# A change to a kernel

A Trainium2 kernel in Tile for eight cores. Each change is traced through the code before it is run; then its result is given, and at the end why.

## The inputs

From the reference program:

~~~python
kernel_name = 'mk_decoder_postln_d1_seqx_r8_316893'
~~~

The reference program's inputs, by name, type and shape, before any split over the cores:

~~~text
x: bfloat16 [4, 256, 256]
ctx_1024: bfloat16 [4, 256, 128]
L0_attn_weight_qkv: bfloat16 [768, 256]
L0_attn_weight_out: bfloat16 [256, 256]
L0_xattn_in_proj_w: bfloat16 [256, 128]
L0_xattn_conv_w: bfloat16 [256, 4]
L0_xattn_conv_b: bfloat16 [256]
L0_xattn_x_proj_w: bfloat16 [40, 256]
L0_xattn_dt_proj_w: bfloat16 [256, 8]
L0_xattn_dt_proj_b: bfloat16 [256]
L0_xattn_A_log: bfloat16 [256, 16]
L0_xattn_D: bfloat16 [256]
L0_ffn_w_gate: bfloat16 [1024, 256]
L0_ffn_w_up: bfloat16 [1024, 256]
L0_ffn_w_down: bfloat16 [256, 1024]
~~~

## The kernel

This version passes the check below. Lines that stand in the diff are not repeated here, as marked.

~~~python
import ml_dtypes
import numpy as np
import concourse.bass as bass
import concourse.tile as tile
from concourse import mybir
from concourse.libnrt import (
    PhysicalAddress,
    get_dma_mask_from_physical,
    logical_to_physical_core_id,
)
F32 = mybir.dt.float32
BF = mybir.dt.bfloat16
F16 = mybir.dt.float16
ACTF = mybir.ActivationFunctionType
OP = mybir.AluOpType
AX = mybir.AxisListType
PSUM = bass.MemoryType.PSUM
MAGIC = 1536.0
NEG = -1.0e30
def input_shard_spec():
    return {
        "x": (None, "hbm", None),
        "ctx_1024": (("core_a", "core_b"), None, None),
        "L0_xattn_dt_proj_w": ("hbm", None),
        "L0_xattn_dt_proj_b": ("hbm",),
        "L0_xattn_A_log": ("hbm", None),
        "L0_xattn_D": ("hbm",),
        "L0_ffn_w_gate": (("core_a", "core_b", "hbm"), None),
        "L0_ffn_w_up": (("core_a", "core_b", "hbm"), None),
        "L0_ffn_w_down": (None, ("core_a", "core_b", "hbm")),
    }
def _peer(arm, rank):
    base = arm.logical - arm.logical % 8
    phys = logical_to_physical_core_id(base + rank, arm.node_id_4, trn_type="TRN2")
    return PhysicalAddress.from_phys(phys), get_dma_mask_from_physical(arm.pa.phys, phys)
def kernel(tc, ins, outs):
    nc = tc.nc
    out = outs[0]
    pe, act, dve, pool, sp = nc.tensor, nc.scalar, nc.vector, nc.gpsimd, nc.sync
    core = np.arange(8)
    tab = np.zeros((8, 128, 8), np.float32)
    tab[:, :, 0] = (core % 2 == 0)[:, None]
    tab[:, :, 1] = (core % 2 == 1)[:, None]
    for m in range(4):
# ... lines 45 to 53 stand in the diff
        tc.tile_pool(name="wk", bufs=4) as wk,
        tc.tile_pool(name="pm", bufs=3, space=PSUM) as pm,
        tc.tile_pool(name="pt", bufs=2, space=PSUM) as pt,
        tc.tile_pool(name="py", bufs=1, space=PSUM) as py,
        tc.manual_schedule(),
    ):
        def S(shape, dt, name):
            return sb.tile(shape, dt, name=name)
        def M(shape, dt):
            return pm.tile(shape, dt, name="m")
        ctx = S([128, 2, 128], BF, "ctx")
        ipw = S([128, 2, 128], BF, "ipw")
        cw = S([128, 2, 4], BF, "cw")
        cb = S([128, 2], BF, "cb")
        xpw = S([40, 256], BF, "xpw")
        dtw = S([128, 8], BF, "dtw")
        dtb = S([128, 1], BF, "dtb")
        alog = S([128, 16], BF, "alog")
        dd = S([128, 1], BF, "dd")
        tabs = S([128, 8], F32, "tabs")
        xt = S([128, 4, 256], BF, "xt")
        xb = S([128, 256], BF, "xb")
        wqkv = S([128, 6, 256], BF, "wqkv")
        wo = S([128, 2, 256], BF, "wo")
        wff = S([128, 3, 256], BF, "wff")
        gath = S([128, 7, 256], BF, "gath")
        wz = S([128, 256], BF, "wz")
# ... lines 81 to 92 stand in the diff
        lnep = S([128, 1], F32, "lnep")
        cinv = S([1, 128], F32, "cinv")
        psum_mine = S([2, 4], F32, "psum_mine")
        dAs = [S([128, 2, 256], F32, f"dA{i}") for i in range(3)]
        y = py.tile([128, 512], F32, name="y")
        def warm(n):
            for _ in range(n):
                pe.matmul(y[:, 256:512], lhsT=wz[:, 0:128], rhs=wz[:], start=True, stop=True)
# ... lines 101 to 106 stand in the diff
        dve.memset(psum_mine[:], 0.0)
        dve.memset(ones[:], 1.0)
# ... lines 109 to 118 stand in the diff
            pool.dma_start(out=cb[:], in_=ins["L0_xattn_conv_b"].rearrange("(a p) -> p a", p=128))
# ... lines 120 to 143 stand in the diff
        rx = S([128, 128], BF, "rx")
        x3 = S([128, 256], BF, "x3")
        ysz = S([128, 256], BF, "ysz")
        with tc.collective(
            replica_groups=[list(range(8))],
            shared_outs=[psum_all[:], wall[:], rx[:], gath[:]],
            sems=5,
        ) as cc:
            cbf = S([128, 2], F32, "cbf")
            dtbf = S([128, 1], F32, "dtbf")
            ddf = S([128, 1], F32, "ddf")
# ... lines 155 to 188 stand in the diff
            xbT = S([128, 2, 128], BF, "xbT")
            def tx(a, eng):
                m = M([128, 512], BF)
                for l in range(4):
                    pe.transpose(m[:, l * 128:(l + 1) * 128], xt[:, l, a * 128:(a + 1) * 128], ident[:])
                return lambda: eng(xT[:, a].rearrange("p l n -> p (l n)"), m[:])
            def tw(a, eng):
                m = M([128, 512], BF)
                for f in range(4):
                    pe.transpose(m[:, f * 128:(f + 1) * 128], wqkv[:, f, a * 128:(a + 1) * 128], ident[:])
                return lambda: eng(wT[:, a, 0:512], m[:])
            def F(n):
                return pt.tile([128, 2, 256], F32, name=n)
            ta = [F("ra"), F("ru")]
# ... lines 203 to 222 stand in the diff
            pe.transpose(ms[0:8, 128:256], dtw[:], ident[:])
            xpT = S([128, 2, 40], BF, "xpT")
            dtwT = S([8, 128], BF, "dtwT")
            bcw = S([128, 2, 2, 8, 16], BF, "bcw")
            dve.tensor_copy(dtwT[:], ms[0:8, 128:256])
            dve.tensor_copy(xpT[:].rearrange("p a k -> p (a k)"), ms[:, 0:80])
            u = S([128, 2, 256], BF, "u")
            for a in range(2):
                for k in range(4):
# ... lines 232 to 315 stand in the diff
                for a in range(2):
                    for f in range(2):
                        pe.transpose(m[:, a, f * 128:(f + 1) * 128], wqkv[:, 4 + f, a * 128:(a + 1) * 128], ident[:])
                return lambda: eng(wT[:, :, 512:768], m[:])
            def two(eng):
                m = M([128, 512], BF)
                for f in range(2):
                    for o in range(2):
                        pe.transpose(m[:, (f * 2 + o) * 128:(f * 2 + o + 1) * 128], wo[:, o, f * 128:(f + 1) * 128], ident[:])
                return lambda: eng(woT[:].rearrange("p f e -> p (f e)"), m[:])
            s = S([128, 4, 16], F32, "s")
            mx = S([128, 16], F32, "mx")
            def score():
                m = M([128, 4, 16], F32)
                pe.matmul(m[:], lhsT=ones[0:1, 0:128], rhs=tabs[0:1, 2:6].unsqueeze(2).to_broadcast([1, 4, 16]), start=True, stop=False)
                for l in range(4):
                    for f in range(2):
                        pe.matmul(m[:, l, f * 8:(f + 1) * 8], lhsT=prod[:, f, l, :], rhs=selw[:, 120:128], start=False, stop=(l == 3 and f == 1))
                return m
            def smax(m):
                dve.tensor_reduce(mx[:], m[:].rearrange("p m h -> p h m"), axis=AX.X, op=OP.max)
                dve.tensor_tensor(s[:], m[:], mx[:].unsqueeze(1).to_broadcast([128, 4, 16]), op=OP.subtract)
                act.activation(s[:], s[:], ACTF.Exp)
            def soft():
                dve.tensor_reduce(mx[:], s[:].rearrange("p m h -> p h m"), axis=AX.X, op=OP.add)
                dve.reciprocal(mx[:], mx[:])
                dve.tensor_tensor(s[:], s[:], mx[:].unsqueeze(1).to_broadcast([128, 4, 16]), op=OP.mult)
            pv = S([128, 4, 256], BF, "pv")
            def pvm(l2):
                m = M([128, 2, 256], F32)
                for i in range(2):
                    for a in range(2):
                        pe.matmul(m[:, i, :], lhsT=xT[:, a, l2 * 2 + i, :], rhs=wT[:, a, 512:768], start=(a == 0), stop=(a == 1))
                vb = S([128, 2, 256], BF, f"vb{l2}")
                def ev():
                    act.copy(vb[:], m[:])
                def mul(eng):
                    eng.tensor_tensor(
                        pv[:, 2 * l2:2 * l2 + 2, :].rearrange("p l (h d) -> p (l h) d", d=16),
                        vb[:].rearrange("p l (h d) -> p (l h) d", d=16),
                        s[:, 2 * l2:2 * l2 + 2, :].rearrange("p l h -> p (l h)").unsqueeze(2).to_broadcast([128, 32, 16]), op=OP.mult)
                return ev, mul
            oT = S([128, 2, 128], BF, "oT")
            def otr():
                mo = M([128, 2, 128], F32)
                for f in range(2):
                    for l in range(4):
                        pe.matmul(mo[:, f, :], lhsT=pv[:, l, f * 128:(f + 1) * 128], rhs=ident[:], start=(l == 0), stop=(l == 3))
                act.copy(oT[:], mo[:])
            lns = {}
            def ln_stats(src, tag):
                st = S([128, 6], F32, tag + "st")
                mv = S([128, 2], F32, tag + "mv")
                dve.bn_stats(st[:], src)
                dve.bn_aggr(mv[:], st[:])
                rs = S([128, 1], F32, tag + "rs")
                act.activation(rs[:], mv[:, 1:2], ACTF.Ln, bias=epst[:, 0:1])
                act.activation(rs[:], rs[:], ACTF.Exp, scale=-0.5)
                return mv, rs
            x1 = S([128, 256], F32, "x1")
            sz = S([128, 256], F32, "sz")
            hold = {}
            def oproj():
                m = M([128, 256], F32)
                hold["x1p"] = m
                pe.matmul(m[:], lhsT=ident[:], rhs=xb[:], start=True, stop=False)
                for f in range(2):
# ... lines 383 to 392 stand in the diff
            def wscale():
                cc.wait_inc(cc.sems[0], inc0, acquire=[psum_all[:]])
                mt = M([128, 32], F32)
                pe.matmul(mt[:], lhsT=cinv[:], rhs=psum_all[0:1].rearrange("p r k -> p (r k)"), start=True, stop=True)
# ... lines 397 to 403 stand in the diff
                for j in range(6):
                    pe.transpose(m[:, j, :], wq[:, j // 2, (j % 2) * 128:(j % 2 + 1) * 128], id16[:])
                return m
            def wsend(m):
                act.activation(wmine[:], m[:].rearrange("p j i -> p (j i)"), ACTF.Copy, bias=-MAGIC)
                hold["inc1"] = cc.remote_dma_broadcast_einops(wall[:], wmine[:], remote_sem=cc.sems[1], repeat="R p f -> S p R f")
# ... lines 410 to 421 stand in the diff
                kb = S([128, 4, 128], BF, f"kb{f}")
                for a in range(2):
# ... lines 424 to 504 stand in the diff
            for a in range(2):
                pe.matmul(m2[:, a * 128:(a + 1) * 128], lhsT=ysz[:, a * 128:(a + 1) * 128], rhs=mI[:, a, :], start=False, stop=False)
            warm(4)
            for arm in tc.SwitchCoreId([mybir.EngineType.Pool], n=256):
                r = arm.logical % 8
                pa_, mask = _peer(arm, r ^ 1)
                cc.remote_dma(
                    rx[:], ysz[:, (1 - r % 2) * 128:(2 - r % 2) * 128], remote_sem=cc.sems[2],
                    pid=pa_.pnc, routing_id=pa_.rid, dma_engine_mask=mask)
            cc.wait_inc(cc.sems[2], 16, acquire=[rx[:]])
            for a in range(2):
                pe.matmul(m2[:, a * 128:(a + 1) * 128], lhsT=rx[:], rhs=mI[:, 1 - a, :], start=False, stop=(a == 1))
            warm(12)
            st2 = S([128, 6], F32, "st2")
            mv2 = S([128, 2], F32, "mv2")
            lv2 = S([128, 1], F32, "lv2")
            sd2 = S([128, 1], F32, "sd2")
            rs2 = S([128, 1], F32, "rs2")
            dve.bn_stats(st2[:], m2[:])
            dve.bn_aggr(mv2[:], st2[:])
            act.activation(lv2[:], mv2[:, 1:2], ACTF.Ln, bias=epst[:, 0:1])
# ... lines 526 to 533 stand in the diff
            dm = S([128, 1], F32, "dm")
            dve.tensor_reduce(dm[:], xc[:], axis=AX.X, op=OP.max, apply_absolute_value=True)
            xs = S([128, 1], F32, "xs")
            dve.scalar_tensor_tensor(xs[:], dm[:], 1.0 / 127.0, sd2[:], op0=OP.mult, op1=OP.add)
            k1 = S([128, 1], F32, "k1")
            dve.reciprocal(k1[:], xs[:])
            xq = S([128, 256], F16, "xq")
            dve.tensor_scalar(xq[:], xc[:], k1[:, 0:1], MAGIC, op0=OP.mult, op1=OP.add)
            m = M([128, 256], F16)
            for a in range(2):
                pe.transpose(m[:, a * 128:(a + 1) * 128], xq[:, a * 128:(a + 1) * 128], id16[:])
            sgu = S([128, 2], F32, "sgu")
            dve.tensor_scalar(sgu[:], ws[:, 0:2], xs[:, 0:1], rs2[:, 0:1], op0=OP.mult, op1=OP.mult)
            xqT = S([128, 2, 128], BF, "xqT")
            dve.tensor_scalar(xqT[:].rearrange("p a n -> p (a n)"), m[:], -MAGIC, None, op0=OP.add)
            cc.wait_inc(cc.sems[1], hold["inc1"], acquire=[wall[:]])
            pool.tensor_scalar(x2[:], xc[:], rs2[:, 0:1], None, op0=OP.mult)
            ep = S([128, 1], F32, "ep")
            h1 = S([128, 1024], F32, "h1")
            gs = S([128, 1024], F32, "gs")
            hm = S([128, 2], F32, "hm")
            ts = [[pt.tile([128, 512], F32, name=n) for n in ("ra", "ru")] for c in range(2)]
            for w in range(2):
                for c in range(2):
                    for a in range(2):
                        pe.matmul(ts[c][w][:], lhsT=xqT[:, a, :], rhs=wall[:, 4 * c:4 * c + 4, w * 256 + a * 128:w * 256 + (a + 1) * 128], start=(a == 0), stop=(a == 1))
            for c in range(2):
                t = ts[c]
                sl = slice(c * 512, (c + 1) * 512)
                act.activation(gs[:, sl], t[0][:], ACTF.Silu, scale=sgu[:, 0:1])
                if c == 0:
                    dve.reciprocal(ep[:], sgu[:, 1:2])
                    dve.tensor_scalar(ep[:], ep[:], 1e-5, None, op0=OP.mult)
                dve.tensor_tensor(h1[:, sl], t[1][:], gs[:, sl], op=OP.mult)
            warm(25)
            dve.tensor_reduce(hm[:, 0:1], h1[:], axis=AX.X, op=OP.max, apply_absolute_value=True)
            hs = S([128, 1], F32, "hs")
            dve.scalar_tensor_tensor(hs[:], hm[:, 0:1], 1.0 / 127.0, ep[:], op0=OP.mult, op1=OP.add)
            k2 = S([128, 1], F32, "k2")
            dve.reciprocal(k2[:], hs[:])
            hq = S([128, 1024], F16, "hq")
            hqT = S([128, 8, 128], BF, "hqT")
            dve.tensor_scalar(hq[:, 0:640], h1[:, 0:640], k2[:, 0:1], MAGIC, op0=OP.mult, op1=OP.add)
            act.activation(hq[:, 640:1024], h1[:, 640:1024], ACTF.Identity, scale=k2[:, 0:1], bias=mgt[:, 0:1])
            so = S([128, 1], F32, "so")
            dve.tensor_scalar(so[:], hs[:], ws[:, 2:3], sgu[:, 1:2], op0=OP.mult, op1=OP.mult)
            for c in range(2):
                m = M([128, 512], F16)
                for j in range(4):
                    pe.transpose(m[:, j * 128:(j + 1) * 128], hq[:, c * 512 + j * 128:c * 512 + (j + 1) * 128], id16[:])
                dst = hqT[:, 4 * c:4 * c + 4, :].rearrange("p j n -> p (j n)")
                if c == 0:
                    dve.tensor_scalar(dst, m[:], -MAGIC, None, op0=OP.add)
                else:
                    act.activation(dst, m[:], ACTF.Copy, bias=-MAGIC)
            act.preload_act_table_set("natural_log_exp_and_others")
            x3p = S([128, 256], F32, "x3p")
            st3 = S([128, 2, 6], F32, "st3")
            mv3 = S([128, 2], F32, "mv3")
            rs3 = S([128, 1], F32, "rs3")
            for f in range(2):
                m3 = M([128, 128], F32)
                fs = slice(f * 128, (f + 1) * 128)
                for r in range(8):
                    pe.matmul(m3[:], lhsT=hqT[:, r, :], rhs=wall[:, r, 512 + f * 128:640 + f * 128], start=(r == 0), stop=(r == 7))
                dve.scalar_tensor_tensor(x3p[:, fs], m3[:], so[:, 0:1], x2[:, fs], op0=OP.mult, op1=OP.add)
                dve.bn_stats(st3[:, f], x3p[:, fs])
            dve.bn_aggr(mv3[:], st3[:].rearrange("p a k -> p (a k)"))
            act.activation(rs3[:], mv3[:, 1:2], ACTF.Ln, bias=epst[:, 0:1])
            act.activation(rs3[:], rs3[:], ACTF.Exp, scale=-0.5)
            dve.tensor_scalar(x3[:], x3p[:], mv3[:, 0:1], rs3[:, 0:1], op0=OP.subtract, op1=OP.mult)
            for arm in tc.SwitchCoreId([mybir.EngineType.Pool], n=256):
                r = arm.logical % 8
                if r == 0:
                    for q in range(2):
                        cc.wait_inc(cc.sems[3 + q], 3 * 16 + 4 * 8, acquire=[gath[q * 64:(q + 1) * 64]])
                else:
                    pa_, mask = _peer(arm, 0)
                    for q in range(2):
                        cc.remote_dma(
                            gath[q * 64:(q + 1) * 64, r - 1, :], x3[q * 64:(q + 1) * 64, :], remote_sem=cc.sems[3 + q],
                            pid=pa_.pnc, routing_id=pa_.rid, dma_engine_mask=mask)
        ov = out[:, :, :].rearrange("b (h p) f -> p (b h) f", p=128)
        act.dma_start(out=ov[:, 0, :], in_=x3[:])
        sp.dma_start(out=ov[0:64, 1:8, :], in_=gath[0:64])
        sp.dma_start(out=ov[64:128, 1:8, :], in_=gath[64:128])
~~~

## The check

Each version is built for the chip and then run in the instruction-level simulator with its race detector on. The run must end, and the outputs must be finite and agree with the reference within bounds. A version can fail by a data race, a semaphore race, a deadlock, NaN or inf, wrong values, a read of memory that it has not written, or a refusal by the build. The simulator fills memory that was never written with NaN and refuses most reads of bytes that still belong to an earlier tile. Tile gives a tile its slot at its first write; tiles of one tag take their slots in the order in which the code first writes them, while other ready work may be reordered; a deadlock over slots is found when the kernel is built.

## Change 1, to the kernel above

~~~diff
--- before.py
+++ after.py
@@ -45,9 +45,9 @@
         tab[:, :, 2 + m] = np.where(m > core // 2, NEG, 0.0)[:, None]
     tabd = nc.inline_tensor(tab, name="core_table")
     p = np.arange(128)[:, None]
-    cst = np.zeros((128, 1536 + 248), np.float32)
-    cst[:, :1536] = (np.arange(512, 2048)[None, :] // 16) == p
-    cst[:, 1536:] = (np.arange(248)[None, :] - 120) == p // 16
+    cst = np.zeros((128, 512 + 248), np.float32)
+    cst[:, :512] = (np.arange(512)[None, :] // 16) == p % 32
+    cst[:, 512:] = (np.arange(248)[None, :] - 120) == p // 16
     cstd = nc.inline_tensor(cst.astype(ml_dtypes.bfloat16), name="sel_table")
     with (
         tc.tile_pool(name="sb", bufs=1) as sb,
@@ -81,12 +81,11 @@
         ident = S([128, 128], BF, "ident")
         identf = S([128, 128], F32, "identf")
         id16 = S([128, 128], F16, "id16")
-        consts = S([128, 1536 + 248], BF, "consts")
-        selw = consts[:, 1536:1784]
+        consts = S([128, 512 + 248], BF, "consts")
+        selw = consts[:, 512:760]
         ones = S([128, 128], F32, "ones")
         onesb = S([128, 248], BF, "onesb")
-        R = S([128, 32, 16], BF, "R")
-        Rf = R[:].rearrange("p e n -> p (e n)")
+        mgt = S([128, 1], F32, "mgt")
         ctxT = S([128, 256], BF, "ctxT")
         xin = S([128, 2, 260], BF, "xin")
         epst = S([128, 4], F32, "epst")
@@ -101,6 +100,7 @@
         dve.memset(wz[:], 0.0)
         dve.memset(onesb[:], 1.0)
         dve.memset(epst[:], 1e-5)
+        dve.memset(mgt[:], MAGIC)
         dve.memset(lnep[:], float(np.log(1e-5)))
         dve.memset(cinv[:], 1.0 / 262144.0)
         dve.memset(xin[:, :, 0:4], 0.0)
@@ -109,10 +109,10 @@
         dve.memset(gath[:], 0.0)
         for t in dAs:
             dve.memset(t[:, :, 0:1], 0.0)
-        sp.dma_start(out=ipw[:], in_=ins["L0_xattn_in_proj_w"].rearrange("(a p) d -> p a d", p=128))
+        act.dma_start(out=ipw[:], in_=ins["L0_xattn_in_proj_w"].rearrange("(a p) d -> p a d", p=128))
         sp.dma_start(out=ctx[:], in_=ins["ctx_1024"][0].rearrange("(a p) d -> p a d", p=128))
         with nc.allow_non_contiguous_dma(reason="tiny per-channel vectors"):
-            act.dma_start(out=cw[:], in_=ins["L0_xattn_conv_w"].rearrange("(a p) k -> p a k", p=128))
+            pool.dma_start(out=cw[:], in_=ins["L0_xattn_conv_w"].rearrange("(a p) k -> p a k", p=128))
             pool.affine_select(
                 out=ident[:], in_=onesb[:, 0:128], pattern=[[-1, 128]], compare_op=OP.is_equal,
                 fill=0.0, base=0, channel_multiplier=1)
@@ -120,24 +120,21 @@
             pool.dma_start(out=dtw[:], in_=ins["L0_xattn_dt_proj_w"][:, :])
             pool.dma_start(out=dtb[:], in_=ins["L0_xattn_dt_proj_b"].rearrange("(p o) -> p o", o=1))
             pool.dma_start(out=dd[:], in_=ins["L0_xattn_D"].rearrange("(p o) -> p o", o=1))
-            pool.tensor_copy(R[:], ident[:, 0:32].unsqueeze(2).to_broadcast([128, 32, 16]))
-        act.dma_start(out=alog[:], in_=ins["L0_xattn_A_log"][:, :])
+        act.preload_act_table_set("silu_and_others")
+        act.dma_start(out=wqkv[:], in_=ins["L0_attn_weight_qkv"].rearrange("(a p) e -> p a e", p=128))
         sp.dma_start(out=xpw[:], in_=ins["L0_xattn_x_proj_w"][:, :])
         sp.dma_start(out=xt[:], in_=ins["x"].rearrange("l p e -> p l e"))
-        sp.dma_start(out=wqkv[:], in_=ins["L0_attn_weight_qkv"].rearrange("(a p) e -> p a e", p=128))
+        sp.dma_start(out=consts[:], in_=cstd[:])
+        sp.dma_start(out=alog[:], in_=ins["L0_xattn_A_log"][:, :])
         pid = sp.partition_id()
+        sp.dma_start(out=tabs[:], in_=tabd[bass.ds(pid, 1), :, :].rearrange("o p k -> (o p) k"))
         sp.dma_start(out=xb[:], in_=ins["x"][bass.ds(pid // 2, 1), :, :].rearrange("o p e -> (o p) e"))
-        sp.dma_start(out=tabs[:], in_=tabd[bass.ds(pid, 1), :, :].rearrange("o p k -> (o p) k"))
         sp.dma_start(out=wff[:, 0, :], in_=ins["L0_ffn_w_gate"][:, :])
         sp.dma_start(out=wff[:, 1, :], in_=ins["L0_ffn_w_up"][:, :])
         sp.dma_start(out=wff[:, 2, :].rearrange("p (a i) -> p a i", a=2), in_=ins["L0_ffn_w_down"].rearrange("(a p) i -> p a i", p=128))
-        sp.dma_start(out=consts[:], in_=cstd[:])
         sp.dma_start(out=wo[:], in_=ins["L0_attn_weight_out"].rearrange("(a p) e -> p a e", p=128))
-        act.preload_act_table_set("natural_log_exp_and_others")
         expA = S([128, 16], BF, "expA")
-        act.activation(expA[:], alog[:], ACTF.Exp)
-        act.preload_act_table_set("silu_and_others")
-        warm(13)
+        warm(10)
         psum_all = S([2, 8, 4], F32, "psum_all")
         wmine = S([128, 768], BF, "wmine")
         wall = S([128, 8, 768], BF, "wall")
@@ -155,34 +152,25 @@
             mI = S([128, 2, 128], BF, "mI")
             mD = S([128, 2, 128], BF, "mD")
             sums = S([128, 3], F32, "sums")
-            RA = S([128, 16, 8, 16], BF, "RA")
-            def ramul(g0, g1):
-                n = (g1 - g0) * 8
+            RA = S([128, 512], BF, "RA")
+            def ramul(j0, j1):
                 pool.tensor_tensor(
-                    RA[:, g0:g1].rearrange("p g e n -> p (g e) n"),
-                    ident[:, 8 * g0:8 * g1].unsqueeze(2).to_broadcast([128, n, 16]),
-                    expA[:].unsqueeze(1).to_broadcast([128, n, 16]), op=OP.mult)
-            pool.tensor_copy(cbf[:], cb[:])
-            ramul(0, 2)
-            pool.tensor_copy(dtbf[:], dtb[:])
-            pool.tensor_copy(ddf[:], dd[:])
-            for a in range(2):
-                pool.tensor_scalar(mI[:, a, :], ident[:], tabs[:, a:a + 1], None, op0=OP.mult)
-            ramul(2, 4)
-            for a in range(2):
-                pool.tensor_scalar(mD[:, a, :], mI[:, a, :], ddf[:, 0:1], None, op0=OP.mult)
-            ramul(4, 8)
-            ramul(8, 12)
-            ramul(12, 16)
+                    RA[:, j0 * 128:j1 * 128].rearrange("p (e n) -> p e n", n=16),
+                    consts[:, j0 * 128:j1 * 128].rearrange("p (e n) -> p e n", n=16),
+                    expA[:].unsqueeze(1).to_broadcast([128, (j1 - j0) * 8, 16]), op=OP.mult)
             dg = S([128, 2, 4, 128], BF, "dg")
-            def diag(a, k0, k1):
+            def diag(a, k0, k1, eng):
                 n = k1 - k0
-                dve.tensor_tensor(
+                eng.tensor_tensor(
                     dg[:, a, k0:k1],
                     ident[:].unsqueeze(1).to_broadcast([128, n, 128]),
                     cw[:, a, k0:k1].unsqueeze(2).to_broadcast([128, n, 128]),
                     op=OP.mult,
                 )
+            diag(1, 0, 4, pool)
+            pool.tensor_copy(cbf[:], cb[:])
+            pool.tensor_copy(dtbf[:], dtb[:])
+            pool.tensor_copy(ddf[:], dd[:])
             wT = S([128, 2, 768], BF, "wT")
             woT = S([128, 2, 256], BF, "woT")
             xT = S([128, 2, 4, 128], BF, "xT")
@@ -203,20 +191,20 @@
             tb = [F("ra"), F("ru")]
             mc = M([128, 256], BF)
             mp = M([128, 256], BF)
-            diag(0, 0, 1)
             for a in range(2):
                 pe.transpose(mc[:, a * 128:(a + 1) * 128], ctx[:, a, :], ident[:])
+            warm(1)
             for a in range(2):
                 pe.transpose(mp[:, a * 128:(a + 1) * 128], ipw[:, a, :], ident[:])
             ipwT = S([128, 256], BF, "ipwT")
             dve.tensor_copy(ctxT[:], mc[:])
             dve.tensor_copy(ipwT[:], mp[:])
-            diag(0, 1, 4)
-            warm(3)
+            diag(0, 0, 4, dve)
+            warm(2)
             for a in range(2):
                 pe.matmul(ta[a][:, 0, :], lhsT=ipwT[:, a * 128:(a + 1) * 128], rhs=ctxT[:], start=True, stop=True)
-                act.copy(xin[:, a, 4:260], ta[a][:, 0, :])
-            diag(1, 0, 4)
+            act.copy(xin[:, 0, 4:260], ta[0][:, 0, :])
+            dve.tensor_copy(xin[:, 1, 4:260], ta[1][:, 0, :])
             ms = M([128, 512], BF)
             for a in range(2):
                 pe.transpose(ms[:, a * 40:(a + 1) * 40], xpw[:, a * 128:(a + 1) * 128], ident[0:40, 0:40])
@@ -232,84 +220,98 @@
                     pe.matmul(tb[a][:, 0, :], lhsT=dg[:, a, k, :], rhs=xin[:, a, 1 + k:257 + k], start=(k == 0), stop=(k == 3))
                 act.activation(u[:, a, :], tb[a][:, 0, :], ACTF.Silu, bias=cbf[:, a:a + 1])
             act.preload_act_table_set("natural_log_exp_and_others")
-            for a in range(2):
-                dve.tensor_copy(
-                    bcw[:, a],
-                    xpT[:, a, 8:40].rearrange("p (b n) -> p b n", b=2).unsqueeze(2).to_broadcast([128, 2, 8, 16]))
             wc = S([128, 2, 128], BF, "wc")
             mw_ = M([128, 2, 128], F32)
             for b in range(2):
                 pe.matmul(mw_[:, b, :], lhsT=xpw[0:8, b * 128:(b + 1) * 128], rhs=dtwT[:], start=True, stop=True)
             dve.tensor_copy(wc[:], mw_[:])
+            for a in range(2):
+                dve.tensor_copy(
+                    bcw[:, a],
+                    xpT[:, a, 8:40].rearrange("p (b n) -> p b n", b=2).unsqueeze(2).to_broadcast([128, 2, 8, 16]))
             ex0 = tx(0, dve.tensor_copy)
-            ex0()
+            for a in range(2):
+                dve.tensor_scalar(mI[:, a, :], ident[:], tabs[:, a:a + 1], None, op0=OP.mult)
             mdt, mut = F("ra"), F("ru")
             md = mdt[:, 0, :]
             mu = mut[:, 0, :]
             for a in range(2):
                 pe.matmul(md, lhsT=wc[:, a, :], rhs=u[:, a, :], start=(a == 0), stop=(a == 1))
             spl = S([128, 256], F32, "spl")
+            splb = S([128, 256], BF, "splb")
+            dlt = S([128, 256], BF, "dlt")
+            mub = S([128, 256], BF, "mub")
             dve.tensor_scalar(spl[:], md, dtbf[:, 0:1], 30.0, op0=OP.add, op1=OP.min)
             act.activation(spl[:], spl[:], ACTF.Exp)
-            act.activation(spl[:], spl[:], ACTF.Ln, bias=1.0)
-            mx_ = M([128, 256], BF)
-            for a in range(2):
-                pe.transpose(mx_[:, a * 128:(a + 1) * 128], xb[:, a * 128:(a + 1) * 128], ident[:])
-            et0 = tw(0, dve.tensor_copy)
-            dve.tensor_copy(xbT[:].rearrange("p a n -> p (a n)"), mx_[:, 0:256])
-            et0()
-            et1 = tw(1, dve.tensor_copy)
-            et1()
+            act.activation(expA[:], alog[:], ACTF.Exp)
+            act.activation(splb[:], spl[:], ACTF.Ln, bias=1.0)
             mb = F("ra")
             for j in range(2):
                 for a in range(2):
                     pe.matmul(mb[:, j, :], lhsT=bcw[:, a, j].rearrange("p e n -> p (e n)"), rhs=u[:, a, :], start=(a == 0), stop=(a == 1))
             for a in range(2):
                 pe.matmul(mu, lhsT=mI[:, a, :], rhs=u[:, a, :], start=(a == 0), stop=(a == 1))
-            ex1 = tx(1, dve.tensor_copy)
+            dve.tensor_scalar(dlt[:], md, dtbf[:, 0:1], None, op0=OP.add)
+            mx_ = M([128, 256], BF)
+            for a in range(2):
+                pe.transpose(mx_[:, a * 128:(a + 1) * 128], xb[:, a * 128:(a + 1) * 128], ident[:])
+            dve.tensor_copy(mub[:], mu)
+            ramul(0, 1)
+            ramul(1, 4)
+            ex0()
+            et0 = tw(0, dve.tensor_copy)
+            et1 = tw(1, act.copy)
             ddu = S([128, 2, 256], BF, "ddu")
-            dve.scalar_tensor_tensor(ddu[:, 0, :], md, dtbf[:, 0:1], spl[:], op0=OP.add, op1=OP.max)
-            dve.tensor_tensor(ddu[:, 1, :], ddu[:, 0, :], mu, op=OP.mult)
+            dve.tensor_tensor(ddu[:, 0, :], dlt[:], splb[:], op=OP.max)
+            dve.tensor_tensor(ddu[:, 1, :], ddu[:, 0, :], mub[:], op=OP.mult)
             bc = S([128, 2, 256], BF, "bc")
             aw = S([128, 3, 256], BF, "aw")
             act.copy(bc[:], mb[:])
+            for a in range(2):
+                pool.tensor_scalar(mD[:, a, :], mI[:, a, :], ddf[:, 0:1], None, op0=OP.mult)
             reps = {}
-            def rsel(g):
-                return Rf[:, g * 128:(g + 1) * 128] if g < 4 else consts[:, (g - 4) * 128:(g - 3) * 128]
+            CH = [(0, 1)] + [(1 + 2 * i, 2) for i in range(7)] + [(15, 1)]
             def rep(c):
                 t = [F("ra"), F("ru")]
                 reps[c] = t
+                g0, n = CH[c]
                 for k in range(2):
-                    for i in range(2):
-                        g = 2 * c + i
-                        w = rsel(g) if k else RA[:, g].rearrange("p e n -> p (e n)")
-                        pe.matmul(t[k][:, i, :], lhsT=w, rhs=ddu[:, k, :], start=True, stop=True)
+                    for i in range(n):
+                        g = g0 + i
+                        q, j = g // 4, g % 4
+                        qs = slice(32 * q, 32 * q + 32)
+                        w = consts if k else RA
+                        pe.matmul(t[k][:, i, :], lhsT=w[qs, j * 128:(j + 1) * 128], rhs=ddu[qs, k, :], start=True, stop=True)
             hcs, dBs, hs_ = {}, {}, {}
             def acts(c):
                 t = reps[c]
+                n = CH[c][1]
                 dA = dAs[c % 3]
-                act.activation(dA[:, :, 1:256], t[0][:, :, 1:256], ACTF.Exp, scale=-1.0)
+                act.activation(dA[:, 0:n, 1:256], t[0][:, 0:n, 1:256], ACTF.Exp, scale=-1.0)
                 if c > 0:
                     dr = wk.tile([128, 2, 256], BF, name="dr")
-                    act.copy(dr[:], t[1][:])
+                    act.copy(dr[:, 0:n], t[1][:, 0:n])
                     hs_[c] = dr
             def dbm(c):
+                n = CH[c][1]
                 dB = wk.tile([128, 2, 256], BF, name="dB")
                 dBs[c] = dB
-                src = hs_[c][:] if c > 0 else reps[c][1][:]
-                dve.tensor_tensor(dB[:], src, bc[:, 0:1, :].to_broadcast([128, 2, 256]), op=OP.mult)
+                src = hs_[c] if c > 0 else reps[c][1]
+                dve.tensor_tensor(dB[:, 0:n], src[:, 0:n], bc[:, 0:1, :].to_broadcast([128, n, 256]), op=OP.mult)
             def scan(c, eng):
                 dA, dB = dAs[c % 3], dBs[c]
+                n = CH[c][1]
                 h = wk.tile([128, 2, 256], BF, name="h")
                 dve.tensor_tensor_scan(
-                    h[:].rearrange("p i t -> p (i t)"), dA[:].rearrange("p i t -> p (i t)"),
-                    dB[:].rearrange("p i t -> p (i t)"), 0.0, op0=OP.mult, op1=OP.add)
+                    h[:, 0:n].rearrange("p i t -> p (i t)"), dA[:, 0:n].rearrange("p i t -> p (i t)"),
+                    dB[:, 0:n].rearrange("p i t -> p (i t)"), 0.0, op0=OP.mult, op1=OP.add)
                 hc = wk.tile([128, 2, 256], BF, name="hc")
-                eng.tensor_tensor(hc[:], h[:], bc[:, 1:2, :].to_broadcast([128, 2, 256]), op=OP.mult)
+                eng.tensor_tensor(hc[:, 0:n], h[:, 0:n], bc[:, 1:2, :].to_broadcast([128, n, 256]), op=OP.mult)
                 hcs[c] = hc
             def ymm(c):
-                for i in range(2):
-                    g = 2 * c + i
+                g0, n = CH[c]
+                for i in range(n):
+                    g = g0 + i
                     pe.matmul(y[:, 0:256], lhsT=selw[:, 120 - 8 * g:248 - 8 * g], rhs=hcs[c][:, i, :], start=False, stop=(g == 15))
             def tv(eng):
                 m = M([128, 2, 256], BF)
@@ -383,10 +385,13 @@
                     pe.matmul(m[:], lhsT=oT[:, f, :], rhs=woT[:, f, :], start=False, stop=(f == 1))
             def x1sz():
                 mv, rs = hold["ln1"]
-                dve.tensor_scalar(x1[:], hold["x1p"][:], mv[:, 0:1], rs[:, 0:1], op0=OP.subtract, op1=OP.mult)
+                nmr = S([128, 1], F32, "nmr")
+                dve.scalar_tensor_tensor(nmr[:], mv[:, 0:1], -1.0, rs[:], op0=OP.mult, op1=OP.mult)
+                act.activation(x1[:], hold["x1p"][:], ACTF.Identity, scale=rs[:, 0:1], bias=nmr[:, 0:1])
                 act.activation(sz[:], x1[:], ACTF.Exp, scale=-1.0)
                 act.activation(sz[:], sz[:], ACTF.Ln, bias=1.0)
                 act.activation(sz[:], sz[:], ACTF.Exp, scale=-1.0)
+                pool.tensor_tensor(sz[:], sz[:], x1[:], op=OP.mult)
             ws = S([128, 3], F32, "ws")
             rws = S([128, 3], F32, "rws")
             wq = S([128, 3, 256], F16, "wq")
@@ -397,7 +402,7 @@
                 return mt
             def wquant():
                 for j in range(3):
-                    dve.tensor_scalar(wq[:, j, :], wff[:, j, :], rws[:, j:j + 1], MAGIC, op0=OP.mult, op1=OP.add)
+                    act.activation(wq[:, j, :], wff[:, j, :], ACTF.Identity, scale=rws[:, j:j + 1], bias=mgt[:, 0:1])
                 dve.tensor_scalar(wq[:], wq[:], MAGIC + 1.0, MAGIC - 1.0, op0=OP.min, op1=OP.max)
             def wtrans():
                 m = M([128, 6, 128], F16)
@@ -410,12 +415,25 @@
             ac = act.copy
             rep(0)
             acts(0)
+            rep(1)
+            dbm(0)
+            scan(0, pool)
+            acts(1)
+            dve.tensor_copy(xbT[:].rearrange("p a n -> p (a n)"), mx_[:, 0:256])
+            et0()
+            dbm(1)
+            et1()
+            ex1 = tx(1, act.copy)
             qT = S([128, 2, 128], BF, "qT")
             mq = M([128, 2, 128], F32)
             for f in range(2):
                 for a in range(2):
                     pe.matmul(mq[:, f, :], lhsT=wT[:, a, f * 128:(f + 1) * 128], rhs=xbT[:, a, :], start=(a == 0), stop=(a == 1))
-            dve.tensor_scalar(qT[:], mq[:], 0.25, None, op0=OP.mult)
+            scan(1, pool)
+            rep(2)
+            acts(2)
+            act.activation(qT[:], mq[:], ACTF.Copy, scale=0.25)
+            ex1()
             prod = S([128, 2, 4, 128], BF, "prod")
             def kprod(f):
                 m = M([128, 4, 128], F32)
@@ -424,81 +442,76 @@
                     pe.matmul(m[:].rearrange("p l n -> p (l n)"), lhsT=wT[:, a, 256 + f * 128:384 + f * 128], rhs=xT[:, a].rearrange("p l n -> p (l n)"), start=(a == 0), stop=(a == 1))
                 act.copy(kb[:], m[:])
                 pool.tensor_tensor(prod[:, f], kb[:], qT[:, f, :].unsqueeze(1).to_broadcast([128, 4, 128]), op=OP.mult)
-            rep(1)
-            ex1()
-            dbm(0)
-            acts(1)
             kprod(0)
-            scan(0, pool)
+            dbm(2)
+            rep(3)
             kprod(1)
-            rep(2)
-            acts(2)
+            acts(3)
             for a in range(2):
                 pe.matmul(y[:, 0:256], lhsT=mD[:, a, :], rhs=u[:, a, :], start=(a == 0), stop=False)
-            dbm(1)
-            scan(1, pool)
-            rep(3)
+            scan(2, pool)
+            dbm(3)
+            rep(4)
             for j in range(3):
                 act.activation(aw[:, j, :], wff[:, j, :], ACTF.Abs, accum_out=sums[:, j:j + 1])
             mS = M([2, 4], F32)
             pe.matmul(mS[:, 0:3], lhsT=ones[:, 0:2], rhs=sums[:], start=True, stop=True)
-            acts(3)
+            acts(4)
             act.activation(psum_mine[:, 0:3], mS[:, 0:3], ACTF.Copy, bias=32768.0e-5)
             inc0 = cc.remote_dma_broadcast_einops(psum_all[:], psum_mine[:], remote_sem=cc.sems[0], repeat="R p f -> S p R f")
             e2 = tv(ac)
             e2()
             sm = score()
-            dbm(2)
-            scan(2, pool)
+            scan(3, pool)
             pool.tensor_copy(id16[:], ident[:])
             pool.tensor_copy(identf[:], ident[:])
             ymm(0)
-            rep(4)
-            acts(4)
+            ymm(1)
+            rep(5)
             smax(sm)
-            dbm(3)
+            acts(5)
+            dbm(4)
             ve0, vm0 = pvm(0)
             ve0()
-            scan(3, pool)
+            scan(4, pool)
             soft()
             vm0(pool)
             ve1, vm1 = pvm(1)
-            rep(5)
-            acts(5)
+            rep(6)
+            acts(6)
             ve1()
             vm1(pool)
-            ymm(1)
+            ymm(2)
             mt = wscale()
-            dbm(4)
+            dbm(5)
             dve.tensor_reduce(ws[:], mt[:].rearrange("p (r k) -> p k r", r=8)[:, 0:3, :], axis=AX.X, op=OP.add)
-            scan(4, pool)
             dve.reciprocal(rws[:], ws[:])
-            rep(6)
-            acts(6)
+            scan(5, pool)
             e1 = two(ac)
             e1()
-            ymm(2)
+            ymm(3)
             otr()
+            rep(7)
+            acts(7)
             wquant()
-            dbm(5)
+            dbm(6)
             mw = wtrans()
             wsend(mw)
-            scan(5, pool)
-            rep(7)
-            acts(7)
             oproj()
-            ymm(3)
-            dbm(6)
-            hold["ln1"] = ln_stats(hold["x1p"][:], "l1")
+            rep(8)
+            acts(8)
             scan(6, pool)
             ymm(4)
+            dbm(7)
+            hold["ln1"] = ln_stats(hold["x1p"][:], "l1")
+            dbm(8)
+            scan(7, pool)
             ymm(5)
-            dbm(7)
+            ymm(6)
             x1sz()
-            scan(7, dve)
-            dve.tensor_tensor(sz[:], sz[:], x1[:], op=OP.mult)
-            ymm(6)
+            scan(8, dve)
             ymm(7)
+            ymm(8)
             dve.tensor_tensor(ysz[:], y[:, 0:256], sz[:], op=OP.mult)
             m2 = M([128, 256], F32)
             pe.matmul(m2[:], lhsT=identf[:], rhs=x1[:], start=True, stop=False)
@@ -526,8 +539,6 @@
             act.activation(sd2[:], lv2[:], ACTF.Exp, scale=0.5, bias=lnep[:, 0:1])
             act.activation(rs2[:], lv2[:], ACTF.Exp, scale=-0.5)
             act.preload_act_table_set("silu_and_others")
-            mgt = S([128, 1], F32, "mgt")
-            pool.memset(mgt[:], MAGIC)
             x2 = S([128, 256], F32, "x2")
             xc = S([128, 256], F32, "xc")
             dve.tensor_scalar(xc[:], m2[:], mv2[:, 0:1], None, op0=OP.subtract)
~~~

### Trace

1. Hunks in order.
 - `cst`/`consts`: the 1536-column selector becomes 512 columns with `p % 32`; `selw` moves to columns 512:760.
 - `R`/`Rf` go; `mgt` is created early and memset by `dve`.
 - Loads move queues: `ipw` and `wqkv` to `act`, `cw` to `pool`; `alog`, `tabs`, `consts` are reordered on `sp`. Table preloads move; `warm(13)` becomes `warm(10)`.
 - `RA` becomes [128, 512]; `diag` takes an engine; `mI` goes to `dve`; `mD` moves later.
 - Delta phase: new `splb`, `dlt`, `mub`; `expA` computed there.
 - `CH` gives 9 chunks of 1 or 2 groups; `rep` slices partitions `qs` of `w` and `ddu`; `acts`, `dbm`, `scan`, `ymm` use `n`.
 - `x1sz` and `wquant` use `Identity` on ScalarE, `sz*x1` moves to `pool`; the schedule is interleaved again.

2. Selector values. `cst[p, e*16+n]` is 1 where `e == p % 32`. For group g, `q, j = g // 4, g % 4`; columns `j*128:(j+1)*128` hold e = 8j..8j+7 and rows 32q..32q+31. The selected channel is 32q + 8j + i = 8g + i, the wanted one. For g=0: channels 0..7; g=4: q=1, j=0, channels 32..39; g=15: q=3, j=3, channels 120..127. `ramul(0, 1)` and `ramul(1, 4)` together fill all 512 columns of `RA`, after `expA`. The values close.

3. Chunk list. `CH` is (0), (1,2), (3,4), (5,6), (7,8), (9,10), (11,12), (13,14), (15). `ymm(8)` ends with g=15 and `stop=(g == 15)`. In chunks 0 and 8, n=1, and every reader uses `0:n`, so the unwritten half of each tile is never read. Column 0 of each `dAs` entry stays zero through the memset, and `acts` writes 1:256 only, so the flattened scan restarts at each group.

4. New operands. `dlt`, `splb`, `mub` are written by VectorE or ScalarE before `ddu`: `dve.tensor_scalar(dlt[:], md, ...)`, `act.activation(splb[:], ...)`, `dve.tensor_copy(mub[:], mu)`. `max(dlt, splb)` replaces the fused form. Pool inputs in `ramul`, `diag`, `mD` and `sz` are all SBUF. `mgt` is memset before `wquant`. `nmr = -mean * rs` gives the same x1. `wq` with `Identity` into F16 rounds at 1536 as before, where the fp16 spacing is 1. Closed.

5. Activation tables. Is `Exp` met under the silu set? `expA` now stands after `act.preload_act_table_set("natural_log_exp_and_others")`, together with the softplus functions. Silu of `u` comes before that line. Closed.

6. Slots of `ra`/`ru` (two each). ra: ta0, tb0, mdt, mb, rep0, rep1, rep2. `rep(0)` takes mdt's slot after `spl` and `dlt` have read it; `rep(1)` takes mb's after `act.copy(bc[:], mb[:])`; `rep(2)` waits for `acts(0)`. ru: ta1, tb1, mut, rep0, rep1, rep2; `rep(1)` waits for `mub`, `rep(2)` for `dbm(0)`. Each reader stands before the new writer, and none depends on a later PE instruction. Later chunks wait on `acts(c-2)`. No cycle.

7. Slots of `m` (three): mc, mp, ms, mw_, tx0, mx_, tw0, tw1, tx1, mq, kprod0, kprod1, mS, tv, score, pvm0, pvm1, mt, two, otr, wtrans, oproj, m2. tw1 needs `ex0()`, which follows `mub` on VectorE; `mu` precedes tw1 on PE. tx1 needs the `xbT` copy, which follows `scan(0)`, fed by `rep(0)`, earlier on PE. kprod0 needs `et1()`, which follows `acts(1)`. kprod1 needs `qT`, which follows `acts(2)`. mt needs `smax` to have read score. oproj needs `e1()`. m2 needs `oT`. All readers are earlier. No deadlock.

8. `wk` with 4 buffers. The `hc` of scan 4 needs `ymm(0)`, which stands before `rep(5)`; hc5 needs `ymm(1)`, hc6 `ymm(2)`, hc7 `ymm(3)`, hc8 `ymm(4)`. All precede. `dAs[c % 3]`: `acts(8)` rewrites the entry read by `scan(5)`, which is earlier on VectorE. Closed.

9. Accumulation in `y`. The `mD` pair opens the group before `ymm(0)`, and no printed `warm` falls between it and `ymm(8)`; `warm(4)` follows the `ysz` read. A stray `start=True` in that bank would have cleared bits; none is printed there.

10. PE row tiles in `rep`. Does the new 32-row contraction put two row tiles into one bank? `F` makes [128, 2, 256] F32, 2048 bytes per partition, exactly one bank. The write is `pe.matmul(t[k][:, i, :], lhsT=w[qs, j * 128:(j + 1) * 128], rhs=ddu[qs, k, :], start=True, stop=True)`. The row position comes from the operands' start partition, 32q.
 - c=0: one group, q=0.
 - c=1: g=1 and 2, both q=0.
 - c=2: g=3 has q=0, rows 0..31; g=4 has q=1, rows 32..63. With k=0 both write `t[0]`: columns 0..255 from row tile 0, then 256..511 from row tile 1, back to back, over all 128 output partitions.
 - c=4: g=7 (q=1) and g=8 (q=2). c=6: g=11 (q=2) and g=12 (q=3).
 - c=8: g=15, q=3, at partition 96, a legal row position.

11. What orders the pair at c=2? Nothing between them uses a semaphore: both are PE instructions, adjacent, with inputs already present. The Trainium skill (TensorE, packing small matmuls) has matmuls in distinct row groups run concurrently, about 4 ns apart at the start, whereas 256 columns take over 100 ns. So queue order does not separate them. The skill's PSUM page states that different row tiles may not access one bank at the same time, and that two TensorE writes from different row tiles of one tiling mode into one bank and quadrant raise `PSUM_COLLISION`, measured at 4 or more fp32 columns per matmul. The two writes here are 256 columns each. Disjoint columns do not help, since the collision is by bank and quadrant. Tile itself gives two TensorE instructions queue order only.

12. Was this in the code before? There `lhsT` spanned 128 rows (`Rf[:, ...]` and `RA[:, g]`), one row tile, so the pair could not overlap. Pairing 2c and 2c+1 would also have kept each pair within one q; the shift by one in `CH` breaks that at groups 3|4, 7|8 and 11|12.

13. Remaining risk. Whether the simulator's detector models overlap of row tiles is not shown by any printed line; if it takes PE as strictly serial, the rest of the change closes.

14. Weighing. Values, slots, tables and operands close. The one unclosed access is the bank shared by two row tiles, first met at `rep(2)` with k=0 and present on every schedule. The forecast is a PSUM bank conflict there.

Verdict before the run: it fails with a data race (chance of passing: 40 in 100).

### Result

The version failed with a data race.

~~~text
concourse.bass_interp.WorkerRaceCondition: Worker process crashed during simulation: 1 (exit code 1), 2 (exit code 1), 3 (exit code 1), 4 (exit code 1), 5 (exit code 1), 6 (exit code 1), 7 (exit code 1), 8 (exit code 1)
Worker 1 raised bass_rust.PsumBankConflict: PSUM bank conflict (core 0): PE WRITE(ra_366) and the earlier PE WRITE(ra_366) both use PSUM bank 3, partitions 0-31, and nothing orders them: the earlier instruction is PE instruction #138 and engine PE is only synchronized with PE instructions through #120. PSUM collision: two Tensor Engine matmuls from different row tiles (stationary operands at SBUF partitions 0 and 32, tiling mode 32x128) write the same PSUM bank quadrant (partitions 0-127 and 0-127) without ordering. The PE array runs different row tiles of one tiling mode concurrently; on trn2 [cut]
Prior Instruction I-368 :  PE Matmult out=[dt.float32@ra_366_set:[[512, 128], [1, 256]]] in=[dt.bfloat16@ddu_309_set:[[512, 32], [1, 256]], dt.bfloat16@RA_206_set+384:[[512, 32], [1, 128]]] start_tensor_calc=True stop_tensor_calc=True tile_size=(32, 128) tile_position=(0, 0) ldweights=False  layer=timed_kernel
Current Instruction I-369 :  PE Matmult out=[dt.float32@ra_366_set+256:[[512, 128], [1, 256]]] in=[dt.bfloat16@ddu_309_set+16384:[[512, 32], [1, 256]], dt.bfloat16@RA_206_set+16384:[[512, 32], [1, 128]]] start_tensor_calc=True stop_tensor_calc=True tile_size=(32, 128) tile_position=(32, 0) ldweights=False  update:S[PE_88]+=10 layer=timed_kernel
Prior Instruction Traceback:
File "kernel.py", line 433, in kernel
rep(2)
File "kernel.py", line 284, in rep
pe.matmul(t[k][:, i, :], lhsT=w[qs, j * 128:(j + 1) * 128], rhs=ddu[qs, k, :], start=True, stop=True)
~~~

## Trying a fix

Steps 10 to 12 found it: I-368 is g=3 (partition 0, columns 0:256) and I-369 is g=4 (partition 32, +256), both into ra_366, bank 3. The message is cut after "on trn2". No chunk may cross a multiple of four groups; a single chunk (3, 1) realigns them all.

~~~diff
--- before.py
+++ after.py
@@ -271,5 +271,5 @@
                 pool.tensor_scalar(mD[:, a, :], mI[:, a, :], ddf[:, 0:1], None, op0=OP.mult)
             reps = {}
-            CH = [(0, 1)] + [(1 + 2 * i, 2) for i in range(7)] + [(15, 1)]
+            CH = [(0, 1), (1, 2), (3, 1)] + [(4 + 2 * i, 2) for i in range(6)]
             def rep(c):
                 t = [F("ra"), F("ru")]
~~~

Chunks become 0, 1-2, 3, then 4-5 to 14-15: still nine, sixteen groups in all, each chunk within one q. Reuse of a bank two chunks later waits for its readers. Slots, schedule and the stop at g=15 are unchanged; chunk 2 uses half its tiles and chunk 8 both halves, which `n` carries. The main remaining risk is a second fault hidden by the first, or the bounds with bf16 `mub`; a pass is likely. Chance of passing: 86 in 100.

The patched version passed the check.

The run confirms the one-line patch in the simulator; the patched version was not run on a chip. It cures the fault: all nine chunks now stay inside one `q`, so the pairs at groups 7|8 and 11|12 are mended too. No wait or extra order is added, and the change keeps its 32-row slices and its nine chunks. A separate bank for each group of a straddling pair would be another place to mend.

## Why change 1 failed

The deciding rule, in the message and on the Trainium skill's PSUM page, is that different row tiles of one tiling mode may not write one bank and quadrant at once, and queue order does not separate them. Before the change the 128-row operands made every matmul of `rep` use a single row tile. A chip is harmed too: the skill measured the collision error at 4 or more fp32 columns per matmul.

The trace in hindsight. The forecast was right, and steps 10 to 12 decided it; the message confirms them for the first straddling pair. One side remark is false: step 1 says that `alog` is reordered on `sp`, while the diff moves that load from `act` to `sp`; nothing in the failure turns on it. The doubt in step 13, whether the detector models overlap of row tiles, is settled: it does. Steps 5 and 9 (table state, other writes to `y`) can be checked in print, since every line that the listing leaves out stands in the diff. Steps 6 to 8 found no slot cycle, and the patched version, with the same order of calls and tiles, was built and passed. The later pairs (7,8) and (11,12) were not run to a report; the patched version no longer has them.

To carry over. When a matmul's contraction is cut to slices of the partitions (here 32), list for each PSUM bank the start partitions of the operands whose matmuls write it; two writes from different row tiles of one tiling mode into one bank and quadrant, with only queue order between them, must be regrouped into chunks without such a pair, as here, or need separate banks, a wait or an explicit drain.
